# A change to a kernel

A Trainium2 kernel in raw Bass. Each change is traced through the code before it is run; then its result is given, and at the end why.

## The inputs

From the reference program:

~~~python
kernel_name = 'mk_recurrent_d1_jaxref_r8_c19768'
_drawn_inputs = setup_inputs
def setup_inputs(seed: int=0):
    np.random.seed(seed)
    _w = jnp.asarray
    def _L0_attn_setup():
        import jax, jax.numpy as jnp
        import numpy as np
        B, S, E, H = (2, 256, 256, 16)
        NOPE, ROPE, VD = (128, 64, 128)
        QH = NOPE + ROPE
        LORA = 64
        ROPE_THETA = 10000.0
        EPS = 1e-06
        def _rope(xp, cos, sin):
            d2 = xp.shape[-1] // 2
            x1, x2 = (xp[..., :d2], xp[..., d2:])
            return jnp.concatenate([x1 * cos - x2 * sin, x2 * cos + x1 * sin], axis=-1)
        key = jax.random.key(seed)
        ks = jax.random.split(key, 5)
        sd = lambda n: 1.0 / np.sqrt(n)
        return {'x': jax.random.normal(ks[0], (B, S, E), jnp.float32), 'wq': jax.random.normal(ks[1], (E, H * QH), jnp.float32) * sd(E), 'wkv_a': jax.random.normal(ks[2], (E, LORA + ROPE), jnp.float32) * sd(E), 'wkv_b': jax.random.normal(ks[3], (LORA, H * (NOPE + VD)), jnp.float32) * sd(LORA), 'wo': jax.random.normal(ks[4], (H * VD, E), jnp.float32) * sd(H * VD), 'kv_norm_scale': jnp.ones((LORA,), jnp.float32)}
    _L0_attn_in = _L0_attn_setup()
    def _L0_ffn_setup():
        import jax, jax.numpy as jnp
        import numpy as np
        HIDDEN = 256
        INTER = 704
        B, S = (2, 256)
        def _ternary(key, shape):
            return jax.random.randint(key, shape, -1, 2).astype(jnp.float32)
        key = jax.random.key(seed)
        ks = jax.random.split(key, 7)
        x = jax.random.normal(ks[0], (B, S, HIDDEN), dtype=jnp.float32)
        gate_w = _ternary(ks[1], (INTER, HIDDEN))
        up_w = _ternary(ks[2], (INTER, HIDDEN))
        down_w = _ternary(ks[3], (HIDDEN, INTER))
        gate_s = jax.random.uniform(ks[4], (INTER,), minval=0.01, maxval=0.1, dtype=jnp.float32)
        up_s = jax.random.uniform(ks[5], (INTER,), minval=0.01, maxval=0.1, dtype=jnp.float32)
        down_s = jax.random.uniform(ks[6], (HIDDEN,), minval=0.01, maxval=0.1, dtype=jnp.float32)
        return {'x': x, 'gate_w': gate_w, 'up_w': up_w, 'down_w': down_w, 'gate_s': gate_s, 'up_s': up_s, 'down_s': down_s}
    _L0_ffn_in = _L0_ffn_setup()
    _d = {'L0_attn_x': _L0_attn_in['x'], 'L0_attn_wq': _L0_attn_in['wq'], 'L0_attn_wkv_a': _L0_attn_in['wkv_a'], 'L0_attn_wkv_b': _L0_attn_in['wkv_b'], 'L0_attn_wo': _L0_attn_in['wo'], 'L0_attn_kv_norm_scale': _L0_attn_in['kv_norm_scale'], 'L0_ffn_gate_w': _L0_ffn_in['gate_w'], 'L0_ffn_up_w': _L0_ffn_in['up_w'], 'L0_ffn_down_w': _L0_ffn_in['down_w'], 'L0_ffn_gate_s': _L0_ffn_in['gate_s'], 'L0_ffn_up_s': _L0_ffn_in['up_s'], 'L0_ffn_down_s': _L0_ffn_in['down_s']}
    _x0 = _d['L0_attn_x']
    _d['L0_attn_x'] = jax.random.normal(jax.random.fold_in(jax.random.key(seed), 1), (1, 2048, 256), dtype=_x0.dtype)
    del _x0
    return _d
def setup_inputs(seed=0):
    import zlib
    import numpy as np
    out = dict(_drawn_inputs(seed))
    spreads = {'L0_attn_kv_norm_scale': (1.0, 0.6)}
    factors = {'L0_ffn_up_s': 2.809}
    for name, (base, spread) in spreads.items():
        noise = np.random.default_rng([zlib.crc32(name.encode()), seed]).standard_normal(out[name].shape)
        drawn = base * np.exp(spread * noise) if base else spread * noise
        out[name] = jnp.asarray(drawn.astype(out[name].dtype))
    for name, factor in factors.items():
        out[name] = (out[name] * factor).astype(out[name].dtype)
    return out
~~~

## The kernel

This version passes the check below. Parts that the changes do not touch are left out, as marked.

~~~python
from contextlib import ExitStack
import concourse.bass as bass
import concourse.mybir as mybir
F32 = mybir.dt.float32
F32R = mybir.dt.float32r
F16 = mybir.dt.float16
BF16 = mybir.dt.bfloat16
ALU = mybir.AluOpType
ACT = mybir.ActivationFunctionType
AX = mybir.AxisListType
P = 128
S, E = 2048, 256
H, NOPE, ROPE, VD, LORA = 16, 128, 64, 128, 64
INTER = 704
# ... lines 15 to 17 left out
NT = S // P
KE = E // P
BANK = 512
BLK = BANK // P
NG = NT // BLK
PAIRS = H // 2
QW = 2 * (NOPE + ROPE)
KVW = 2 * (NOPE + VD)
IT = -(-INTER // P)
SBANKS = 5
VW = 2 * LORA + 1
HALF = NT // 2
LAG = 2
PU = 2 * HALF
NU = PAIRS * PU
W0 = HALF * P
W12 = (HALF + 1) * P
TILE_ORDER = [t for k in range(HALF) for t in (NT - 1 - k, k)]
def step_of(u):
    return u % PU // 2
# ... lines 38 to 49 left out
def banks(u, m):
    n1 = -(-width(u, 1) // BANK)
    return (range(0, 2), range(2, 2 + n1), range(2 + n1, SBANKS))[m]
SPLIT, BY_ACT, BY_DVE = "split", "act", "dve"
class Slots:
    def __init__(self, base=None):
        self.kinds, self.counts, self.at = [], [], {}
        self.count = dict(base or {"ready": 0, "hi": 0, "act": 0, "dve": 0})
    def add(self, name, kind):
        self.count["ready"] += 1
        if kind == SPLIT:
            self.count["hi"] += 1
# ... lines 62 to 65 left out
    def after(self, kind, name):
        return self.counts[self.at[name]][kind]
class Steps:
    def __init__(self, names):
        self.names = names
        self.index = {n: i + 1 for i, n in enumerate(names)}
    def after(self, name):
        return self.index[name]
# ... lines 74 to 79 left out
KIND.update({f"q{h}{g}": SPLIT for h in "AB" for g in range(NG)})
KIND.update({f"outT{q}": SPLIT for q in range(NG)})
KIND.update({f"outP{q}{h}": BY_DVE for q in range(NG) for h in "ab"})
FFN_UP = [("up", w, k, half) for w in range(2) for k in range(KE) for half in range(2)]
FFN_DOWN = [("down", i) for i in range(IT // 2)]
FFN_PREP = FFN_UP + FFN_DOWN
KIND.update({"up": SPLIT, "down": SPLIT})
JOBS_BEFORE = {3: ["outP2a", "outP2b"], 4: ["outT3"], 5: ["outP3a"], 6: ["outP3b"]}
JOBS_OWN = {0: ["qB2"], 1: ["qA1"], 2: ["qB1"], 7: ["wvo"], 8: ["outT0"], 11: ["outP0a", "outP0b"], 12: ["outT1"],
# ... lines 89 to 97 stand in the diff
    if 0 <= u < NU:
        last = pair == PAIRS - 1
        jobs += [(name, pair - 1) for name in JOBS_BEFORE.get(k, ())] if pair > 0 else [(name, pair) for name in JOBS_FIRST.get(k, ())]
        jobs += [(name, pair) for name in JOBS_OWN.get(k, ()) if (name, pair) not in OUT_LAST.values()]
        if last:
            done = sum(n for i, n in FFN_COUNT.items() if i < k)
            jobs += FFN_PREP[done:done + FFN_COUNT.get(k, 0)]
        else:
            jobs += [(name, pair + 1) for name in JOBS_NEXT.get(k, ())]
# ... lines 107 to 112 left out
for u in range(-1, NU):
# ... lines 114 to 116 left out
for name in OUT_LAST.values():
# ... lines 118 to 120 left out
def after(kind, name):
    return slots_of(name).after(kind, name)
GROUP_ORDER = (3, 0, 2, 1)
def rope(g):
    return [f"rope{g}.{i}" for i in range(3)]
def side(h, g):
    return [f"{h}{g}hi", f"{h}{g}lo"]
POOL_KEY = [[f"rms{n}"] + [f"kr{n}.{i}" for i in range(6)] for n in range(NG)]
POOL_W = ["wpe_hi", "wpe_lo", "wkvs"]
# ... lines 130 to 140 stand in the diff
    steps = [(name, pair) for name in POOL_OWN.get(k, ())]
    if last:
        steps += POOL_FFN.get(k, [])
# ... lines 144 to 150 stand in the diff
    return NG * pair + GROUP_ORDER.index(g)
def scores_through(u, m=2):
    return 3 * u + m + 1
def queries_free(head, g, pair):
    if pair == 0:
        return 0
    return scores_through((pair - 1) * PU + (PU // 2 if g in (3, 0) else PU) - 2 + head)
def mla_gated_ffn_kernel(nc, x, wq, wkv_a, wkv_b, wo, kv_scale, gate_w, up_w, down_w, gate_s, up_s,
                         down_s, cos_in, sin_in, cosT_in, sinT_in, out):
    with ExitStack() as ctx:
        def sem(name):
            return ctx.enter_context(nc.semaphore(name))
        def sb(name, shape, dt=F32, where=ctx):
            return where.enter_context(nc.sbuf_tensor(name, shape, dt))
        xT_hi = sb("xT_hi", [P, KE, S], F32R)
        xT_lo = sb("xT_lo", [P, KE, S], F32R)
        acc = sb("acc", [P, NT, E])
        ident = sb("ident", [P, P])
        attn = ExitStack()
        def ab(name, shape, dt=F32):
# ... lines 171 to 180 stand in the diff
        wqT = ab("wqT", [P, 2, KE, P])
        wkvs = ab("wkvs", [P, KVW])
        wkT = ab("wkT", [P, 2, LORA])
        wvT = ab("wvT", [P, 2, 2, P])
        wo_sb = ab("wo_sb", [P, 2, E])
        Q_hi, Q_lo = [[None, None], [None, None]], [[None, None], [None, None]]
        for part, groups in enumerate(("30", "21")):
            for head in range(2):
                Q_hi[head][part] = ab(f"Q{'AB'[head]}{groups}_hi", [P, 2, BANK], F32R)
                Q_lo[head][part] = ab(f"Q{'AB'[head]}{groups}_lo", [P, 2, BANK], F32R)
        K_hi, K_lo = ab("K_hi", [P, S], F32R), ab("K_lo", [P, S], F32R)
        def queries(q, head, g):
            i = GROUP_ORDER.index(g)
            return q[head][i // 2][:, i % 2, :]
# ... lines 195 to 201 left out
        kcat = ub("kcat", [P, NT, 2 * LORA])
        kn = ub("kn", [P, NT, LORA])
        cos_sb = ub("cos_sb", [P, NT, ROPE // 2])
        sin_sb = ub("sin_sb", [P, NT, ROPE // 2])
        sq = ub("sq", [P, BLK, LORA])
        krope_c = ub("krope_c", [P, NT, ROPE])
        krope_s = ub("krope_s", [P, NT, ROPE])
        krot = ub("krot", [P, NT, ROPE])
# ... lines 210 to 218 left out
        prob0 = ab("prob0", [P, 2, W0])
        prob12 = ab("prob12", [P, 2, W12])
        hl0 = ab("hl0", [P, 2, 2 * W0], F16)
        hl12 = ab("hl12", [P, 2, 2 * W12], F16)
        pT0 = ab("pT0", [P, 2, 2 * HALF, P], F16)
        pT12 = ab("pT12", [P, 2, 2 * (HALF + 1), P], F16)
        o_tiles = ab("o_tiles", [P, 2, BLK, P])
        oT_hi = ab("oT_hi", [P, BANK], F32R)
        oT_lo = ab("oT_lo", [P, BANK], F32R)
        v = ab("v", [P, NT, VW + 1], F16)
        ones = ab("ones", [P, 1])
        wvo_hi = ab("wvo_hi", [P, E], F32R)
        wvo_lo = ab("wvo_lo", [P, E], F32R)
        scale_sb = ab("scale_sb", [LORA, 1])
        mask = ab("mask", [P, P], BF16)
        identb = ab("identb", [P, P], BF16)
        part_max = ab("part_max", [P, 2, 2])
        neg_max = ab("neg_max", [P, 4])
        rinv = ab("rinv", [P, 2, 4])
# ... lines 238 to 243 left out
        up_scale = fb("up_scale", [P, 2, IT])
# ... lines 245 to 260 left out
        x_loaded = [sem(f"x_loaded{n}") for n in range(NG)]
        consts_loaded = sem("consts_loaded")
        tables_loaded = [sem(f"tables_loaded{g}") for g in range(NG)]
        wq_loaded, wkv_loaded, wo_loaded = sem("wq_loaded"), sem("wkv_loaded"), sem("wo_loaded")
        slot_ready, hi_done = sem("slot_ready"), sem("hi_done")
        act_freed, dve_freed = sem("act_freed"), sem("dve_freed")
        pool_done = sem("pool_done")
# ... lines 268 to 271 left out
        swapped, rope_b = sem("swapped"), sem("rope_b")
# ... lines 273 to 275 left out
        turned0, turned12 = [[sem(f"turned{m}_even"), sem(f"turned{m}_odd")] for m in ("0", "12")]
# ... lines 277 to 311 left out
        def _(sp):
            xv = x[0].rearrange("(t p) d -> p t d", p=P)
            for n in range(NG):
                sp.dma_start(acc[:, BLK * n:BLK * n + BLK, :], xv[:, BLK * n:BLK * n + BLK, :]).then_inc(x_loaded[n], 16)
            def load(pair):
                wqv = wq.rearrange("(k e) n -> e k n", k=KE)
                sp.dma_start(wq_sb[:], wqv[:, :, pair * QW:(pair + 1) * QW]).then_inc(wq_loaded, 16)
                sp.dma_start(wkvs[0:LORA, :], wkv_b[:, pair * KVW:(pair + 1) * KVW]).then_inc(wkv_loaded, 16)
            def load_wo(pair):
                wov = wo.rearrange("(h d) n -> d h n", d=VD)
                sp.dma_start(wo_sb[:], wov[:, pair * 2:pair * 2 + 2, :]).then_inc(wo_loaded, 16)
            def load_ffn():
                whole = INTER // P
                rest = INTER - whole * P
                sp.wait_ge(pool_done, POOL.after("down_zero"))
                for w, src in enumerate((gate_w, up_w)):
                    sp.dma_start(up_raw[:, w, 0:whole, :], src[0:whole * P, :].rearrange("(t p) e -> p t e", p=P)).then_inc(ffn_loaded, 16)
                    sp.dma_start(up_raw[0:rest, w, whole, :], src[whole * P:INTER, :]).then_inc(ffn_loaded, 16)
                for w, src in enumerate((gate_s, up_s)):
                    with nc.allow_non_contiguous_dma(reason="scales, one value to a partition"):
                        sp.dma_start(up_scale[:, w, 0:whole], src[0:whole * P].rearrange("(t p) -> p t", p=P)).then_inc(ffn_loaded, 16)
                        sp.dma_start(up_scale[0:rest, w, whole:whole + 1], src[whole * P:INTER].rearrange("(p o) -> p o", o=1)).then_inc(ffn_loaded, 16)
                sp.dma_start(down_raw[:, :, 0:INTER], down_w.rearrange("(k p) i -> p k i", p=P)).then_inc(ffn_loaded, 16)
                with nc.allow_non_contiguous_dma(reason="scales, one value to a partition"):
                    sp.dma_start(down_scale[:], down_s.rearrange("(k p) -> p k", p=P)).then_inc(ffn_loaded, 16)
            def load_tables(g):
                sp.dma_start(cosT[:, query_cols(g)], cosT_in[:, query_cols(g)]).then_inc(tables_loaded[g], 16)
                sp.dma_start(sinT[:, query_cols(g)], sinT_in[:, query_cols(g)]).then_inc(tables_loaded[g], 16)
            def swap(g, pair):
                half = ROPE // 2
                sp.wait_ge(hi_done, after("hi", (f"qB{g}", pair)))
                n = group_no(g, pair)
                if n >= 1:
                    before = GROUP_ORDER[(n - 1) % NG], (n - 1) // NG
# ... lines 346 to 352 stand in the diff
                    sp.wait_ge(pv_done, scores_through(u - 2, 0))
                sp.dma_start_transpose(pT0[:, u % 2], hl0[:, u % 2, :]).then_inc(turned0[u % 2], 16)
            def turn_rest(u):
                sp.wait_ge(lo_dve, u + 1)
                sp.wait_ge(pool_done, POOL.after(("rest", u)))
                if u >= 2:
                    sp.wait_ge(pv_done, scores_through(u - 2, 2))
                sp.dma_start_transpose(pT12[:, u % 2], hl12[:, u % 2, :]).then_inc(turned12[u % 2], 16)
            load(0)
            load_wo(0)
            for g in GROUP_ORDER[:2]:
                load_tables(g)
            for g in GROUP_ORDER[:2]:
                swap(g, 0)
            for g in GROUP_ORDER[2:]:
# ... lines 368 to 377 stand in the diff
                    sp.wait_ge(pool_done, POOL.after(("wpe_lo", pair)))
                    load(pair + 1)
# ... lines 380 to 386 stand in the diff
            yv = out[0].rearrange("(t p) d -> p t d", p=P)
            for u in range(2 * NG):
                sp.wait_ge(y_done, u + 1)
                sp.dma_start(yv[:, 2 * u:2 * u + 2, :], y[:, u % 2]).then_inc(stored[u % 2], 16)
            for done in stored:
                sp.wait_ge(done, 16 * NG)
        @block.tensor
        def _(pe_eng):
# ... lines 395 to 416 left out
            def prep_job(name, pair):
                ps = slot((name, pair))
                if name == "wqT":
                    pe_eng.wait_ge(wq_loaded, 16 * (pair + 1))
                    for h in range(2):
                        for k in range(KE):
                            c = h * (NOPE + ROPE)
                            last = nc.tensor.transpose(ps[:, (h * KE + k) * P:(h * KE + k + 1) * P], wq_sb[:, k, c:c + NOPE], ident[:])
                elif name == "wkvT":
                    pe_eng.wait_ge(pool_done, POOL.after(("wkvs", pair)))
                    for i in range(4):
                        last = nc.tensor.transpose(ps[:, i * P:(i + 1) * P], wkvs[:, i * P:(i + 1) * P], ident[:])
                elif name == "wabs":
                    pe_eng.wait_ge(act_freed, after("act", ("wkvT", pair)))
                    for k in range(KE):
                        for h in range(2):
                            c = k * P + h * LORA
                            last = nc.tensor.matmul(ps[:, c:c + LORA], wqT[:, h, k, :], wkT[:, h, :], start=True, stop=True)
                else:
                    h, g = "AB".index(name[1]), int(name[2])
                    pe_eng.wait_ge(dve_freed, after("dve", ("wabs", pair)))
                    pe_eng.wait_ge(pool_done, POOL.after(("wpe_lo", pair)))
                    if pair == 0:
                        pe_eng.wait_ge(dve_freed, after("dve", ("xT", g, KE - 1)))
                    c = query_cols(g)
                    last = exact(ps, [(wc_hi[:, k, h, :], wc_lo[:, k, h, :], xT_hi[:, k, c], xT_lo[:, k, c]) for k in range(KE)])
                last.then_inc(slot_ready, 1)
            def out_job(name, pair):
                ps = slot((name, pair))
                if name == "wvo":
                    pe_eng.wait_ge(wo_loaded, 16 * (pair + 1))
                    for h in range(2):
                        last = nc.tensor.matmul(ps[:, 0:E], wvT[:, pair % 2, h, :], wo_sb[:, h, :], start=(h == 0), stop=(h == 1))
# ... lines 450 to 452 left out
                if name.startswith("outT"):
                    pe_eng.wait_ge(norm_done, (pair * PU + 4 * q + 4) // 2)
# ... lines 455 to 463 left out
            def ffn_job(name):
                ps = slot(name)
                if name in FFN_UP:
                    _, w, k, half = name
                    pe_eng.wait_ge(pool_done, POOL.after(f"up_scaled{w}"))
                    for j in range(IT // 2):
                        last = nc.tensor.transpose(ps[:, j * P:(j + 1) * P], up_raw[:, w, half * (IT // 2) + j, k * P:(k + 1) * P], ident[:])
                else:
                    pe_eng.wait_ge(pool_done, POOL.after("down_scaled"))
# ... lines 473 to 484 left out
            def scores(u, m):
                pair, k = u // PU, step_of(u)
                head, t, w, k0 = head_of(u), tile_of(u, m), width(u, m), first_key(m)
                if u >= 1:
                    pe_eng.wait_ge(exp_done, scores_through(u - 1, max(i for i in range(3) if set(banks(u - 1, i)) & set(banks(u, m)))))
                if k % (HALF // 2) == 0 and m != 1:
                    g = t // BLK
                    pe_eng.wait_ge(dve_freed, after("dve", (f"q{'AB'[head]}{g}", pair)))
                    if pair == 0 and head == 0 and g in GROUP_ORDER[:2]:
                        pe_eng.wait_ge(queries_split, GROUP_ORDER.index(g) + 1)
                    else:
                        pe_eng.wait_ge(pool_done, POOL.after((f"{'AB'[head]}{g}lo", pair)))
                q = slice(t % BLK * P, (t % BLK + 1) * P)
                q_hi, q_lo = queries(Q_hi, head, t // BLK), queries(Q_lo, head, t // BLK)
                for i, b in enumerate(banks(u, m)):
                    c0 = i * BANK
                    c = min(BANK, w - c0)
                    ends = c0 + c == w and m > 0
                    for j, (a, kk) in enumerate(((q_hi, K_hi), (q_hi, K_lo), (q_lo, K_hi))):
                        mm = nc.tensor.matmul(s_ps[:, b, 0:c], a[:, q], kk[:, k0 + c0:k0 + c0 + c],
                                              start=(j == 0), stop=(j == 2 and not ends))
                    if ends:
                        mm = nc.tensor.matmul(s_ps[:, b, c - P:c], identb[:], mask[:], start=False, stop=True)
                mm.then_inc(scores_ready, 1)
            def weigh(u, m):
# ... lines 510 to 514 left out
                c0 = (LORA + 1) * (2 * head_of(u) + m // 2)
                whole, part = o_ps[:, c0:c0 + LORA + 1], o_ps[:, c0:c0 + LORA]
                for b in range(n):
                    kb = first_key(m) // P + b
                    nc.tensor.matmul(whole, pT[:, b, :], v[:, kb, 0:LORA + 1], start=(m != 1 and b == 0), stop=False)
                    nc.tensor.matmul(part, pT[:, b, :], v[:, kb, LORA + 1:VW], start=False, stop=False)
                    last = nc.tensor.matmul(whole, pT[:, n + b, :], v[:, kb, 0:LORA + 1], start=False, stop=(m > 0 and b == n - 1))
                last.then_inc(pv_done, 1)
            def setup_job(name):
                ps = slot(name)
                n = name[1]
                if name[0] == "xT":
                    k = name[2]
                    pe_eng.wait_ge(xn_done, BLK * (n + 1))
                    for j in range(BLK):
                        last = nc.tensor.transpose(ps[:, j * P:(j + 1) * P], acc[:, BLK * n + j, k * P:(k + 1) * P], ident[:])
                elif name[0] == "kv":
                    pe_eng.wait_ge(wkva_done, 2)
                    pe_eng.wait_ge(dve_freed, after("dve", ("xT", n, KE - 1)))
                    for j in range(BLK):
                        last = exact(ps[:, j * P:(j + 1) * P], [(*a, wkva_hi[:, k, :], wkva_lo[:, k, :]) for k, a in enumerate(x_tile(BLK * n + j))])
                else:
                    pe_eng.wait_ge(kcat_done, n + 1)
                    pe_eng.wait_ge(pool_done, POOL.after(f"kr{n}.5"))
                    for j in range(BLK):
                        last = nc.tensor.transpose(ps[:, j * P:(j + 1) * P], kcat[:, BLK * n + j, :], ident[:])
                last.then_inc(slot_ready, 1)
            def gate_up(j):
# ... lines 543 to 545 left out
                if j == 0:
                    pe_eng.wait_ge(exp_done, 3 * NU)
                    pe_eng.wait_ge(dve_freed, after("dve", FFN_DOWN[-1]))
                c = slice(n * BANK, (n + 1) * BANK)
# ... lines 550 to 554 left out
                if j in OUT_LAST:
                    out_job(*OUT_LAST[j])
            pe_eng.wait_ge(pool_done, POOL.after("ident"))
            for _ in range(WARM_UP):
                nc.tensor.transpose(o_ps[:, 0:P], ident[:], ident[:])
            for name in SETUP_ORDER:
                if name[0] in ("xT", "kv", "K"):
                    setup_job(name)
                else:
# ... lines 564 to 575 stand in the diff
                    weigh(u - LAG, 2)
                for name in jobs_at(u):
                    job(name)
                for j in range(*EARLY.get(u, (0, 0))):
                    gate_up(j)
            def down(n):
                pe_eng.wait_ge(hid_lo_done, IT * (n + 1))
                if n == 0:
                    pe_eng.wait_ge(norm_done, NU // 2)
# ... lines 585 to 594 left out
            for j in range(max(stop for _, stop in EARLY.values()), NG * IT):
# ... lines 596 to 598 left out
            down(NG - 1)
        @block.scalar
        def _(act):
            def copy(dst, src):
                return nc.scalar.activation(dst, src, ACT.Copy)
# ... lines 604 to 606 left out
            def prep_job(name, pair):
                ps = slot_of((name, pair))
                if name == "wqT":
                    copy(wqT[:].rearrange("p h k e -> p (h k e)"), ps).then_inc(act_freed, 1)
                elif name == "wkvT":
                    blocks = ps.rearrange("p (h v c) -> p h v c", h=2, v=2)
                    copy(wkT[:], blocks[:, :, 0, 0:LORA])
                    copy(wvT[:, pair % 2, 0, 0:LORA], blocks[:, 0, 1, 0:LORA])
                    copy(wvT[:, pair % 2, 1, LORA:P], blocks[:, 1, 1, 0:LORA]).then_inc(act_freed, 1)
                elif name == "wabs":
                    copy(wc_hi[:, :, :, ROPE:P], ps[:, 0:KE * P].rearrange("p (k h c) -> p k h c", k=KE, h=2)).then_inc(hi_done, 1)
# ... lines 618 to 628 stand in the diff
            def out_job(name, pair):
                if name == "wvo":
                    copy(wvo_hi[:], slot_of((name, pair))[:, 0:E]).then_inc(hi_done, 1)
                elif name.startswith("outT"):
                    copy(oT_hi[:], slot_of((name, pair))).then_inc(hi_done, 1)
            def ffn_job(name):
                ps = slot_of(name)
                if name == FFN_UP[0]:
                    act.wait_ge(pool_done, POOL.after(("B1lo", PAIRS - 1)))
                    act.wait_ge(scores_ready, scores_through((PAIRS - 1) * PU + PU // 2 - 1))
                if name in FFN_UP:
                    _, w, k, half = name
                    c = IT // 2 * P
                    copy(upT_hi[:, w, k, half * c:(half + 1) * c], ps[:, 0:c]).then_inc(hi_done, 1)
                else:
                    i = name[1]
                    copy(downT_hi[:, 2 * i:2 * i + 2, :].rearrange("p t e -> p (t e)"), ps).then_inc(hi_done, 1)
            def job(name):
                if name in FFN_PREP:
                    ffn_job(name)
                elif name[0].startswith("out") or name[0] == "wvo":
                    out_job(*name)
                else:
                    prep_job(*name)
# ... lines 653 to 662 stand in the diff
                    act.wait_ge(pool_done, POOL.after(("low", u - 2)))
                elif m > 0 and u >= 2:
                    act.wait_ge(lo_dve, u - 1)
                    act.wait_ge(pool_done, POOL.after(("rest", u - 2)))
                r = (2 * u + m // 2) % 4
                nc.scalar.activation(prob_of(u, m), score_bank(u, m), ACT.Exp, bias=neg_max[:, r:r + 1]).then_inc(exp_done, 1)
            def prob_high(u, m):
                act.wait_ge(exp_done, scores_through(u, m))
                if u >= 2:
                    act.wait_ge(turned_sem(u - 2, m), turned_count(u - 2))
                copy(halves_of(u, m)[:, 0:width(u, m)], prob_of(u, m)).then_inc(prob_hi, 1)
# ... lines 674 to 677 left out
            for name in SETUP_ORDER:
                if name[0] == "xT":
                    _, n, k = name
                    copy(xT_hi[:, k, n * BANK:(n + 1) * BANK], slot_of(name)).then_inc(hi_done, 1)
                elif name[0] == "kv":
                    n = name[1]
                    copy(kraw[:, BLK * n:BLK * n + BLK, :].rearrange("p t c -> p (t c)"), slot_of(name)).then_inc(act_freed, 1)
                elif name[0] == "K":
                    _, n = name
                    copy(K_hi[:, n * BANK:(n + 1) * BANK], slot_of(name)).then_inc(hi_done, 1)
# ... lines 688 to 692 left out
            for u in range(NU + 1):
                if u < NU:
# ... lines 695 to 700 left out
                if u < NU:
                    pair, k = divmod(u, PU)
                    if k in ROPE_B_OWN:
                        rope_of_b(ROPE_B_OWN[k], pair)
                    if k in ROPE_B_NEXT and pair < PAIRS - 1:
                        rope_of_b(ROPE_B_NEXT[k], pair + 1)
                    prob_high(u, 1)
                    prob_high(u, 2)
            def hidden_hi(j):
# ... lines 710 to 713 left out
                copy(hid_hi[:, n % 2, it, :], hid[:, j % 2, :]).then_inc(hid_hi_done, 1)
# ... lines 715 to 720 left out
            for j in range(NG * IT):
# ... lines 722 to 725 left out
                if j in OUT_LAST:
                    out_job(*OUT_LAST[j])
# ... lines 728 to 736 left out
        def _(dve):
# ... lines 738 to 742 left out
            def lo_of(name, dst, hi, cols=slice(0, BANK)):
                dve.wait_ge(hi_done, after("hi", name))
                nc.vector.tensor_tensor(dst, slot_bank(name)[:, cols], hi, ALU.subtract).then_inc(dve_freed, 1)
            def wabs_lo_of(name):
                dve.wait_ge(hi_done, after("hi", name))
                nc.vector.tensor_tensor(wc_lo[:, :, :, ROPE:P], slot_bank(name)[:, 0:KE * P].rearrange("p (k h c) -> p k h c", k=KE, h=2),
                                        f32(wc_hi[:, :, :, ROPE:P]), ALU.subtract).then_inc(dve_freed, 1)
            def query_lo(name):
                h, g = "AB".index(name[0][1]), int(name[0][2])
                dve.wait_ge(hi_done, after("hi", name))
                nc.vector.tensor_tensor(queries(Q_lo, h, g)[ROPE:P, :], slot_bank(name)[ROPE:P, :], f32(queries(Q_hi, h, g)[ROPE:P, :]),
                                        ALU.subtract).then_inc(dve_freed, 1)
            def out_job(name, pair):
# ... lines 756 to 763 left out
                high, low = TILE_ORDER[4 * q + 2 * half:4 * q + 2 * half + 2]
                tiles = acc[:, low:high + 1:high - low, :]
                dve.wait_ge(slot_ready, after("ready", (name, pair)))
                ps = slot_bank((name, pair)).rearrange("p (t e) -> p t e", t=2)
                nc.vector.tensor_tensor(tiles, ps, tiles, ALU.add).then_inc(dve_freed, 1)
# ... lines 769 to 785 left out
            def row_max(u, m):
                src = score_bank(u, m)
                r = (2 * u + m // 2) % 4
                dve.wait_ge(scores_ready, scores_through(u, m))
                if m == 2:
                    nc.vector.tensor_reduce(neg_max[:, r:r + 1], src, AX.X, ALU.max, negate=True).then_inc(max_ready, 1)
                    return
                nc.vector.tensor_reduce(part_max[:, u % 2, m:m + 1], src, AX.X, ALU.max).then_inc(part_done, 1)
# ... lines 794 to 801 left out
            def normalise(u):
# ... lines 803 to 807 left out
                nc.vector.reciprocal(r, o[:, :, :, LORA]).then_inc(recip_done, 1)
                dve.wait_ge(recip_done, n + 1)
                q, j = divmod(k // 2, 2)
                if j == 0 and (q >= 2 or pair > 0):
                    dve.wait_ge(slot_ready, after("ready", (f"outT{(q - 2) % NG}", pair - (q < 2))))
                nc.vector.tensor_tensor(o_tiles[:, q % 2, 2 * j:2 * j + 2, :].rearrange("p t (h c) -> p h t c", h=2), o[:, :, :, 0:LORA],
                                        r.unsqueeze(3).to_broadcast([P, 2, 2, LORA]), ALU.mult).then_inc(norm_done, 1)
# ... lines 815 to 823 left out
            def normalise_x(n):
                dve.wait_ge(pool_done, POOL.after(f"rstd{n}"))
                for t in range(BLK * n, BLK * n + BLK):
                    nc.vector.tensor_scalar(acc[:, t, :], acc[:, t, :], mv[:, t, 0:1], rstd[:, t:t + 1],
                                            ALU.subtract, ALU.mult).then_inc(xn_done, 1)
# ... lines 829 to 832 left out
            def squares(n):
# ... lines 834 to 836 left out
                then_wait(nc.vector.tensor_tensor(sq[:], ckv, ckv, ALU.mult))
                then_wait(nc.vector.tensor_reduce(ss[:, tiles], sq[:], AX.X, ALU.add))
                nc.vector.tensor_scalar(ms_eps[:, tiles], ss[:, tiles], 1.0 / LORA, EPS_RMS, ALU.mult, ALU.add).then_inc(ms_ready, 1)
            def values_and_keys(n):
                tiles = slice(BLK * n, BLK * n + BLK)
                dve.wait_ge(pool_done, POOL.after(f"rms{n}"))
                then_wait(nc.vector.tensor_tensor(kn[:, tiles, :], kraw[:, tiles, 0:LORA],
                                                  rms[:, tiles].unsqueeze(2).to_broadcast([P, BLK, LORA]), ALU.mult))
                then_wait(nc.vector.tensor_copy(v[:, tiles, 0:LORA], kn[:, tiles, :]))
                nc.vector.tensor_tensor(v[:, tiles, LORA + 1:VW], kn[:, tiles, :], v[:, tiles, 0:LORA], ALU.subtract)
                nc.vector.tensor_scalar(kcat[:, tiles, ROPE:P], kn[:, tiles, :], SCALE, None, ALU.mult).then_inc(kcat_done, 1)
# ... lines 848 to 850 left out
            def split_first(g):
                src = pe[0:ROPE, group_no(g, 0) % 2, :]
                hi, lo = queries(Q_hi, 0, g)[0:ROPE, :], queries(Q_lo, 0, g)[0:ROPE, :]
                dve.wait_ge(pool_done, POOL.after((f"rope{g}.2", 0)))
                then_wait(nc.vector.tensor_copy(hi, src))
                nc.vector.tensor_tensor(lo, src, f32(hi), ALU.subtract).then_inc(queries_split, 1)
# ... lines 857 to 893 left out
            def hidden(j):
# ... lines 895 to 897 left out
                nc.vector.tensor_tensor(hid[:, j % 2, :], s_ps[:, 2 * (j % 2) + 1, :], silu_g[:, j % 2, :], ALU.mult).then_inc(hid_done, 1)
                if j in OUT_LAST:
                    out_job(*OUT_LAST[j])
            for u in range(-1, NU + LAG + 1):
                if u == NU + LAG:
# ... lines 903 to 906 left out
                if u + 1 < NU:
                    row_max(u + 1, 0)
                    row_max(u + 1, 1)
                if u <= NU:
                    for name in jobs_at(u - 1):
                        job(name)
                if 0 <= u < NU:
                    prob_low(u, 3 - smaller(u))
                if u + 1 < NU:
                    row_max(u + 1, 2)
            def finish(u):
# ... lines 918 to 921 left out
                nc.vector.tensor_tensor(y[:, u % 2], gate[:, u % 2], acc[:, tiles, :], ALU.mult).then_inc(gated, 1)
# ... lines 923 to 926 left out
            for j in range(NG * IT):
# ... lines 928 to 932 left out
            for u in range(2 * NG - 4, 2 * NG):
                finish(u)
        @block.gpsimd
        def _(pool):
            def run(name, issue, *waits):
                value = POOL.after(name)
                if value > 1:
                    pool.wait_ge(pool_done, value - 1)
                for s, n in waits:
                    pool.wait_ge(s, n)
                issue().then_inc(pool_done, 1)
            def tt(dst, a, b, op):
                return lambda: nc.gpsimd.tensor_tensor(dst, a, b, op)
            def memset(ap, value):
                return lambda: nc.gpsimd.memset(ap, value)
            def weight_step(name, pair):
                pew = wq_sb[:].rearrange("p k (h c) -> p k h c", h=2)[:, :, :, NOPE:NOPE + ROPE]
                if name == "wpe_hi":
                    free = ((slot_ready, after("ready", ("qB1", pair - 1))),) if pair > 0 else ()
                    run((name, pair), tt(wc_hi[:, :, :, 0:ROPE], pew, ones[:].unsqueeze(2).unsqueeze(3).to_broadcast([P, KE, 2, ROPE]), ALU.mult),
                        (wq_loaded, 16 * (pair + 1)), *free)
                elif name == "wpe_lo":
                    run((name, pair), tt(wc_lo[:, :, :, 0:ROPE], pew, wc_hi[:, :, :, 0:ROPE].bitcast(F32), ALU.subtract))
                else:
                    run((name, pair), tt(wkvs[0:LORA, :], wkvs[0:LORA, :], scale_sb[:].to_broadcast([LORA, KVW]), ALU.mult),
                        (wkv_loaded, 16 * (pair + 1)), (consts_loaded, 64))
            def rope_step(name, pair):
                g, i = int(name[4]), int(name[6])
                n = group_no(g, pair)
# ... lines 962 to 968 stand in the diff
                else:
                    run((name, pair), tt(turned, turned, q_swap[:], ALU.add))
# ... lines 971 to 977 stand in the diff
                    added = ((rope_b, n + 1),) if head else ()
                    run((name, pair), tt(hi, src, ones[0:ROPE, :].to_broadcast([ROPE, BANK]), ALU.mult), *free, *added)
                else:
                    run((name, pair), tt(lo, src, hi.bitcast(F32), ALU.subtract))
            def ffn_step(name):
                if name == "up_zero":
                    run(name, memset(up_raw[:, :, IT - 1, :], 0.0))
                elif name == "up_scale_zero":
                    run(name, memset(up_scale[:], 0.0))
                elif name == "down_zero":
                    run(name, memset(down_raw[:, :, INTER:IT * P], 0.0))
                elif name == "down_scaled":
                    run(name, tt(down_raw[:], down_raw[:], down_scale[:].unsqueeze(2).to_broadcast([P, KE, IT * P]), ALU.mult), (ffn_loaded, 16 * 10))
                else:
                    w = int(name[-1])
                    run(name, tt(up_raw[:, w], up_raw[:, w], up_scale[:, w, :].unsqueeze(2).to_broadcast([P, IT, E]), ALU.mult), (ffn_loaded, 16 * 10))
            def step(name):
                if isinstance(name, str):
                    ffn_step(name)
                elif name[0].startswith("rope"):
                    rope_step(*name)
                elif name[0] in POOL_W:
                    weight_step(*name)
                else:
                    split_step(*name)
            def prob_low(u, m):
                w = width(u, m)
                both = halves_of(u, m)
                run(("rest" if m else "low", u), tt(both[:, w:2 * w], prob_of(u, m), both[:, 0:w], ALU.subtract), (prob_hi, scores_through(u, m)))
            def rotate(name, src, dst, c_buf, s_buf, n, *waits):
                half = ROPE // 2
# ... lines 1009 to 1014 left out
                run(name(0), tt(whole(c_buf), whole(src), table(cos_sb, 2), ALU.mult), *waits)
                run(name(1), tt(part(s_buf, 0), part(src, 1), table(sin_sb, 1), ALU.mult))
                run(name(2), tt(part(s_buf, 1), part(src, 0), table(sin_sb, 1), ALU.mult))
                run(name(3), tt(part(dst, 0), part(c_buf, 0), part(s_buf, 0), ALU.subtract))
                run(name(4), tt(part(dst, 1), part(c_buf, 1), part(s_buf, 1), ALU.add))
            def key_scale(n):
                c = slice(BLK * n, BLK * n + BLK)
                run(f"rms{n}", tt(rms[:, c], ms_eps[:, c], minus_half[:], ALU.pow), (ms_ready, n + 1))
            def rotate_key(n):
                c = slice(BLK * n, BLK * n + BLK)
                rotate(lambda i: f"kr{n}.{i}", kraw[:, c, LORA:P], krot[:, c, :], krope_c[:, c, :], krope_s[:, c, :], n,
                       (act_freed, after("act", ("kv", n))), (consts_loaded, 64))
                run(f"kr{n}.5", lambda: nc.gpsimd.tensor_scalar(kcat[:, c, 0:ROPE], krot[:, c, :], SCALE, 1.0, ALU.mult, ALU.mult))
            run("half", memset(minus_half[:], -0.5))
            run("ones", memset(ones[:], 1.0))
            run("ident0", memset(ident[:], 0.0))
            run("ident", lambda: nc.gpsimd.affine_select(out=ident[:], in_=ident[:], compare_op=ALU.not_equal, fill=1.0,
                                                         base=0, pattern=[[-1, P]], channel_multiplier=1))
            run("wkvs0", memset(wkvs[LORA:P, :], 0.0))
            run("wvT0", memset(wvT[:], 0.0))
            run("v1", memset(v[:, :, LORA:LORA + 1], 1.0))
            run("identb", lambda: nc.gpsimd.tensor_copy(identb[:], ident[:]))
            run("mask0", memset(mask[:], 0.0))
            run("mask", lambda: nc.gpsimd.affine_select(out=mask[:], in_=mask[:], compare_op=ALU.is_ge, fill=MASKED,
                                                        base=0, pattern=[[-1, P]], channel_multiplier=1))
            for n in range(NG):
                c = slice(BLK * n, BLK * n + BLK)
                run(f"rstd{n}", tt(rstd[:, c], var_eps[:, c], minus_half[:], ALU.pow), (var_ready, n + 1))
# ... lines 1043 to 1048 left out
            for name in rope(3):
                rope_step(name, 0)
            key_scale(2)
            rotate_key(2)
            key_scale(3)
            rotate_key(3)
            for name in side("B", 3):
                split_step(name, 0)
            for name in rope(0):
                rope_step(name, 0)
            for name in side("B", 0):
# ... lines 1060 to 1067 stand in the diff
                if j == 0:
                    pool.wait_ge(pool_done, POOL.after(("rest", NU - 1)))
                pool.wait_ge(hid_hi_done, j + 1)
                nc.gpsimd.tensor_tensor(hid_lo[:, n % 2, it, :], hid[:, j % 2, :], hid_hi[:, n % 2, it, :].bitcast(F32), ALU.subtract).then_inc(hid_lo_done, 1)
_INS = ["L0_attn_x", "L0_attn_wq", "L0_attn_wkv_a", "L0_attn_wkv_b", "L0_attn_wo", "L0_attn_kv_norm_scale",
        "L0_ffn_gate_w", "L0_ffn_up_w", "L0_ffn_down_w", "L0_ffn_gate_s", "L0_ffn_up_s", "L0_ffn_down_s"]
def kernel(**inputs):
    import numpy as _np
    import concourse.bacc as _bacc
# ... lines 1077 to 1079 left out
    inv = (1.0 / _np.float32(10000.0) ** (_np.arange(0, ROPE, 2, dtype=_np.float32) / _np.float32(ROPE))).astype(_np.float32)
# ... lines 1081 to 1083 left out
    sign = _np.repeat(_np.float32([-1, 1, -1, 1]), ROPE // 2)[:, None]
# ... lines 1085 to 1091 left out
    for name in ("cos_dram", "sin_dram"):
        args.append(nc.dram_tensor(name, (S, ROPE // 2), F32, kind="ExternalInput").ap())
    for name in ("cosT_dram", "sinT_dram"):
        args.append(nc.dram_tensor(name, (P, S), F32, kind="ExternalInput").ap())
# ... lines 1096 to 1099 left out
~~~

## The check

Each version is built for the chip and then run in the instruction-level simulator with its race detector on. The run must end, and the outputs must be finite and agree with the reference within bounds. A version can fail by a data race, a semaphore race, a deadlock, NaN or inf, wrong values, a read of memory that it has not written, or a refusal by the build. The simulator fills memory that was never written with NaN and refuses most reads of bytes that still belong to an earlier tile.

## Change 1, to the kernel above

~~~diff
--- before.py
+++ after.py
@@ -89,9 +89,9 @@
             13: ["outP1a", "outP1b"], 14: ["outT2"]}
 JOBS_NEXT = {4: ["wqT"], 5: ["wkvT"], 6: ["wabs"], 7: ["qA3"], 8: ["qB3"], 9: ["qA0"], 10: ["qB0"], 15: ["qA2"]}
 JOBS_FIRST = {0: ["qA2"]}
-FFN_COUNT = {7: 1, 8: 1, 9: 2, 10: 2, 12: 1, 14: 2, 15: 2}
+FFN_COUNT = {8: 1, 9: 2, 10: 2, 12: 1, 13: 1, 14: 2, 15: 2}
 EARLY = {PU * PAIRS - 1: (0, 2), PU * PAIRS: (2, 4)}
-OUT_LAST = {j: (name, PAIRS - 1) for j, name in ((0, "outT2"), (1, "outP2a"), (2, "outP2b"), (5, "outT3"), (7, "outP3a"), (8, "outP3b"))}
+OUT_LAST = {j: (name, PAIRS - 1) for j, name in ((0, "outP1b"), (1, "outT2"), (2, "outP2a"), (3, "outP2b"), (5, "outT3"), (7, "outP3a"), (8, "outP3b"))}
 def jobs_at(u):
     pair, k = divmod(u, PU)
     jobs = []
@@ -130,11 +130,12 @@
 POOL_SETUP = ["half", "ones", "ident0", "ident", "wkvs0", "wvT0", "v1", "identb", "mask0", "mask"] + [
     f"rstd{n}" for n in range(NG)] + [(w, 0) for w in POOL_W] + POOL_KEY[0] + POOL_KEY[1] + [(r, 0) for r in rope(3)] + POOL_KEY[2] + POOL_KEY[3] + [
     (r, 0) for r in side("B", 3) + rope(0) + side("B", 0)]
-POOL_NEXT = {1: ["wkvs"], 6: ["wpe_hi", "wpe_lo"], 9: rope(3)[:1], 10: rope(3)[1:], 11: rope(0)[:1] + side("A", 3), 12: rope(0)[1:] + ["B3hi"],
-             13: ["B3lo"] + side("A", 0), 14: side("B", 0)}
-POOL_OWN = {1: rope(2)[:1], 2: rope(2)[1:], 3: rope(1)[:1] + side("A", 2), 4: rope(1)[1:] + ["B2hi"], 5: ["B2lo"] + side("A", 1), 6: side("B", 1)}
-POOL_FFN = {4: ["up_zero", "up_scale_zero", "down_zero"], 6: ["up_scaled0"], 7: ["up_scaled1"], 8: ["down_scaled"]}
-ROPE_B_OWN, ROPE_B_NEXT = {4: 2, 6: 1}, {12: 3, 14: 0}
+POOL_NEXT = {1: ["wkvs"], 3: ["wpe_hi"], 4: ["wpe_lo"], 9: ["rope3.0"], 10: ["rope3.1", "rope3.2"], 11: side("A", 3), 12: ["rope0.0", "B3hi"],
+             13: ["rope0.1", "rope0.2"], 14: side("A", 0) + ["B3lo"], 15: side("B", 0)}
+POOL_OWN = {1: ["rope2.0"], 2: ["rope2.1", "rope2.2"], 3: side("A", 2), 4: ["rope1.0", "B2hi"], 5: ["rope1.1", "rope1.2"], 6: side("A", 1) + ["B2lo"],
+            7: side("B", 1)}
+POOL_FFN = {5: ["up_zero", "up_scale_zero", "down_zero"], 7: ["up_scaled0"], 8: ["up_scaled1"], 9: ["down_scaled"]}
+ROPE_B_OWN, ROPE_B_NEXT = {4: 2, 7: 1}, {12: 3, 15: 0}
 def steps_at(u):
     pair, k = divmod(u, PU)
     last = pair == PAIRS - 1
@@ -144,7 +145,7 @@
     else:
         steps += [(name, pair + 1) for name in POOL_NEXT.get(k, ())]
     return steps
-POOL = Steps(POOL_SETUP + [name for u in range(NU) for name in [("low", u), ("rest", u)] + steps_at(u)])
+POOL = Steps(POOL_SETUP + [name for u in range(NU) for name in [("low", u)] + steps_at(u)[:1] + [("rest", u)] + steps_at(u)[1:]])
 def query_cols(g):
     return slice(g * BANK, (g + 1) * BANK)
 def group_no(g, pair):
@@ -171,10 +172,10 @@
             return sb(name, shape, dt, attn)
         cosT = ab("cosT", [P, S])
         sinT = ab("sinT", [P, S])
-        q_pe = ab("q_pe", [P, BANK])
+        q_pe = ab("q_pe", [P, 2, BANK])
         q_swap = ab("q_swap", [P, BANK])
         pe = ab("pe", [P, 2, BANK])
-        pe_b = ab("pe_b", [LORA, 2, BANK])
+        pe_b = ab("pe_b", [LORA, BANK])
         wq_sb = ab("wq_sb", [P, KE, QW])
         wc_hi = ab("wc_hi", [P, KE, 2, P], F32R)
         wc_lo = ab("wc_lo", [P, KE, 2, P], F32R)
@@ -346,7 +347,7 @@
                     sp.wait_ge(pool_done, POOL.after((f"rope{before[0]}.2", before[1])))
                 for i in range(4):
                     a, b = slice(i * half, (i + 1) * half), slice((i ^ 1) * half, (i ^ 1) * half + half)
-                    sp.dma_start(q_swap[a, :], q_pe[b, :]).then_inc(swapped, 16)
+                    sp.dma_start(q_swap[a, :], q_pe[b, n % 2, :]).then_inc(swapped, 16)
             def turn_first(u):
                 sp.wait_ge(pool_done, POOL.after(("low", u)))
                 if u >= 2:
@@ -368,10 +369,10 @@
                 load_tables(g)
             for u in range(NU):
                 pair, k = divmod(u, PU)
+                turn_first(u)
                 for name in jobs_at(u - 1):
                     if name[0].startswith("qB"):
                         swap(int(name[0][2:]), name[1])
-                turn_first(u)
                 turn_rest(u)
                 if pair < PAIRS - 1 and k == 0:
                     sp.wait_ge(slot_ready, after("ready", ("wabs", pair)))
@@ -380,7 +381,7 @@
                 if pair < PAIRS - 1 and k == 8:
                     sp.wait_ge(slot_ready, after("ready", ("wvo", pair)))
                     load_wo(pair + 1)
-                if pair == PAIRS - 1 and k == 4:
+                if pair == PAIRS - 1 and k == 5:
                     load_ffn()
             sp.wait_ge(pv_done, 3 * NU)
             sp.dma_start(x_in[:], xv).then_inc(x_again, 16)
@@ -564,12 +565,16 @@
                     prep_job(*name)
             pe_eng.wait_ge(dve_freed, SETUP.count["dve"])
             for u in range(-1, NU + LAG):
+                first = (u + 1) % PU == 0
                 if u + 1 < NU:
                     scores(u + 1, 0)
-                    scores(u + 1, 1)
+                    if not first:
+                        scores(u + 1, 1)
                 if u >= LAG:
                     weigh(u - LAG, 0)
                 if u + 1 < NU:
+                    if first:
+                        scores(u + 1, 1)
                     scores(u + 1, 2)
                 if u >= LAG:
                     weigh(u - LAG, 1)
@@ -618,11 +623,11 @@
                 else:
                     h, g = "AB".index(name[1]), int(name[2])
                     n = group_no(g, pair)
-                    if n >= 1:
-                        before = GROUP_ORDER[(n - 1) % NG], (n - 1) // NG
-                        act.wait_ge(swapped, 64 * n)
+                    if n >= 2:
+                        before = GROUP_ORDER[(n - 2) % NG], (n - 2) // NG
+                        act.wait_ge(swapped, 64 * (n - 1))
                         act.wait_ge(pool_done, POOL.after((f"rope{before[0]}.0", before[1])))
-                    copy(q_pe[h * ROPE:(h + 1) * ROPE, :], ps[0:ROPE, :])
+                    copy(q_pe[h * ROPE:(h + 1) * ROPE, n % 2, :], ps[0:ROPE, :])
                     if pair > 0:
                         act.wait_ge(scores_ready, queries_free(h, g, pair))
                     copy(queries(Q_hi, h, g)[ROPE:P, :], ps[ROPE:P, :]).then_inc(hi_done, 1)
@@ -653,10 +658,10 @@
             def rope_of_b(g, pair):
                 n = group_no(g, pair)
                 act.wait_ge(pool_done, POOL.after((f"rope{g}.2", pair)))
-                if n >= 2:
-                    before = GROUP_ORDER[(n - 2) % NG], (n - 2) // NG
+                if n >= 1:
+                    before = GROUP_ORDER[(n - 1) % NG], (n - 1) // NG
                     act.wait_ge(pool_done, POOL.after((f"B{before[0]}lo", before[1])))
-                copy(pe_b[:, n % 2, :], pe[ROPE:P, n % 2, :]).then_inc(rope_b, 1)
+                copy(pe_b[:], pe[ROPE:P, n % 2, :]).then_inc(rope_b, 1)
             def exponentials(u, m):
                 act.wait_ge(max_ready, 2 * u + 1 + m // 2)
                 if m == 0 and u >= 2:
@@ -962,7 +967,7 @@
                 turned = pe[:, n % 2, :]
                 if i == 0:
                     done = ((queries_split, n - 1),) if 2 <= n < 4 else ()
-                    run((name, pair), tt(turned, q_pe[:], cosT[:, query_cols(g)], ALU.mult), (hi_done, after("hi", (f"qB{g}", pair))),
+                    run((name, pair), tt(turned, q_pe[:, n % 2, :], cosT[:, query_cols(g)], ALU.mult), (hi_done, after("hi", (f"qB{g}", pair))),
                         (tables_loaded[g], 32), *done)
                 elif i == 1:
                     run((name, pair), tt(q_swap[:], q_swap[:], sinT[:, query_cols(g)], ALU.mult), (swapped, 64 * (n + 1)))
@@ -971,7 +976,7 @@
             def split_step(name, pair):
                 head, g = "AB".index(name[0]), int(name[1])
                 n = group_no(g, pair)
-                src = (pe_b if head else pe)[0:ROPE, n % 2, :]
+                src = pe_b[:] if head else pe[0:ROPE, n % 2, :]
                 hi, lo = queries(Q_hi, head, g)[0:ROPE, :], queries(Q_lo, head, g)[0:ROPE, :]
                 if name.endswith("hi"):
                     free = ((scores_ready, queries_free(head, g, pair)),) if pair > 0 else ()
@@ -1060,8 +1065,10 @@
                 split_step(name, 0)
             for u in range(NU):
                 prob_low(u, 0)
+                for name in steps_at(u)[:1]:
+                    step(name)
                 prob_low(u, smaller(u))
-                for name in steps_at(u):
+                for name in steps_at(u)[1:]:
                     step(name)
             for j in range(NG * IT):
                 n, it = divmod(j, IT)
~~~

### Trace

1. Hunks in order.
- `FFN_COUNT` moves one job from k=7 to k=13. `OUT_LAST` gains `outP1b` at j=0, and `outT2`, `outP2a`, `outP2b` shift to j=1, 2, 3.
- `POOL_NEXT`, `POOL_OWN`, `POOL_FFN`, `ROPE_B_*` are rescheduled. `POOL` puts one step between `low` and `rest`.
- `q_pe` becomes [P,2,BANK], and `pe_b` becomes [LORA,BANK].
- `swap` reads `q_pe[b, n % 2, :]`. SP issues `turn_first` before swaps, and `load_ffn` moves to k=5.
- PE delays `scores(u+1,1)` behind `weigh(u-LAG,0)` when `(u+1)%16==0`.
- ACT `prep_job` waits on n-2, and `rope_of_b` waits on n-1.
- Pool reads `q_pe[:, n % 2, :]` and `pe_b[:]`, and its loop is split around `rest`.

2. FFN counts. The old sum is 1+1+2+2+1+2+2=11 and the new sum is 1+2+2+1+1+2+2=11. `FFN_PREP` has 8+3=11 entries (IT=6), so none is dropped. Job 0 now runs at k=8 and waits `up_scaled0`, a k=7 step. Job 4 is the first with w=1 and runs at k=10; `up_scaled1` is at k=8. `FFN_DOWN[0]` is job 8 at k=14, and `down_scaled` is at k=9. Every scaling precedes its transposes.

3. Does `OUT_LAST` break the oT chain? `outP1b` is removed from k=13 by `not in OUT_LAST.values()` and issued after `gate_up(0)` at PE u=127. The job after it is `outT2`. ACT's `oT_hi` overwrite follows the slot_ready of `outT2`, if `slot_of` waits as its use implies (body left out). PE matmuls complete in program order, so `outP1b` has by then read oT. `outP2a` at j=2 needs both halves of `outT2`, written at j=1 by ACT and DVE.

4. Can that j=1 position hang? `gate_up(2)` and `gate_up(3)` are issued at PE u=128, before `weigh(127,·)` at u=129, and reuse the `s_ps` banks of j=0 and j=1. DVE's `hidden(0)` and `hidden(1)` must therefore already precede anything needing `weigh(127)`; lines 903 to 906 are left out. `outT2` needs norm_done (112+12)//2=62, through u=123, which does not depend on that weigh. PE, ACT and DVE all key on the same j, so slot order stays one order, if lines 118 to 120 add the slots in dict order. No cycle is visible.

5. Single `pe_b`. `rope_of_b` n waits for B lo of n-1. Pool order inside a pair:
- B2hi k4, B2lo k6, B1hi k7, B1lo k7, B3hi k12, B3lo k14, B0hi k15, B0lo k15.
- ACT copies are at k4 (g2), k7 (g1), k12 (g3), k15 (g0).

g1 waits B2lo (k6), g3 waits B1lo (k7), g0 waits B3lo (k14), and the next pair's g2 waits B0lo (k15). Each reader has finished before the overwrite. In setup, g0 (n=1) waits B3lo, which Pool issues before `rope(0)`.

6. B1hi at k7 and B0hi at k15 are first steps and now sit before `rest`. Does ACT's copy need that same `rest`? In iteration u `rope_of_b` precedes `prob_high(u,1)`. The printed exponential wait asks for `rest` of u-2. For u=7 the copy wants rope1.2 (k5) and B2lo (k6), both earlier. For u=15 it wants rope0.2 (k13) and B3lo (k14). `rest(7)` then waits for prob_hi, which follows the copy. Lines 695 to 700 are left out; with exponentials of u there is no circle.

7. `q_pe` double buffer. The writer of n waits `swapped >= 64*(n-1)` and rope(n-2).0. Groups 0 to n-2 contribute exactly 64*(n-1). Could group n-1's DMAs fill the count early? Swap n-1 waits rope(n-2).2, which follows rope(n-2).1 and its wait for 64*(n-1). So those increments cannot mix. First trip: n=2 waits 64 and rope3.0. Middle: n=4 (qA3 at k7) waits rope2.0 (k1) and 192. Last: n=31 waits 1920 and rope0.0 of pair 7. Rope .0 waits hi_done of qB for its own group.

8. `q_swap` is still single. Swap n waits rope(n-1).2 and rope n.1 waits 64*(n+1). SP swaps g2 at k1, g1 at k3, g3 at k9, g0 at k11. Pool takes .1 at k2, k5, k10, k13. rope2.1 at k2 is before `rest(2)`; its swap is issued at SP k1 before `turn_rest(1)`, needing hi_done of a k0 job and rope0.2 of k13. Swap g1 at k3 needs rope2.2, issued after `rest(2)`; SP has already passed `turn_rest(2)`. No cycle.

9. `pe` reuse. rope1.0 at k4 writes the half of g0, whose B0hi ended at k15. rope3.0 at k9 replaces g2, copied before B2hi (k4). rope0.0 at k12 replaces g1, copied before B1hi (k7), and precedes B3hi, which reads `pe_b`. rope2.0 at k1 replaces g3, copied at k12. For pair 0 the `queries_split` wait still covers `split_first`.

10. Queries reach the scores in time. u=8 needs A2lo (k3) and A1lo (k6). u=9 needs B2lo (k6) and B1lo (k7), waited on in PE iteration 8. B1lo needs `rest(7)`, whose inputs come from scores of 7. u=16 needs A3lo (k11) and A0lo (k14); u=17 needs B3lo (k14) and B0lo (k15). Overwrites keep `queries_free`: A3 at k11 and A0 at k14 need scores through u=6, B3 and B0 through u=7.

11. `wpe_hi` at k3 instead of k6. It overwrites `wc_hi[..0:ROPE]`, last read by qB1 at k2, and waits slot_ready of qB1. `wpe_lo` follows at k4. The data load is issued by SP at k0, and `wq_loaded` is waited on. The later load waits `wpe_lo` and `wabs`.

12. PE reorder. For u=15 the order is scores(16,0), weigh(13,0), scores(16,1), scores(16,2), weigh(13,1). weigh(13,0) depends on low(13), not on scores of 16. `scores_ready` and `pv_done` each keep order 0, 1, 2. m=1 skips the query wait, but it shares m=0's row (`r` uses m//2), and m=0 is still first. At u=-1 no weigh exists.

13. FFN memory. The declarations of `up_raw` and `down_raw` are left out. The zero steps still follow rope1.2, after the tables, `q_pe` and `q_swap` die. `upT_hi` still waits B1lo and the first-half scores. `q_pe` plus 2048 bytes and `pe_b` minus 2048 leave the total unchanged. SP's `load_ffn` at k5 waits `down_zero`, whose Pool predecessors need only swap g1 from SP k3 and work of iterations up to 5. Shapes agree: `pe_b[:]` is [64,512], and `q_pe[:, n % 2, :]` is [128,512] in SBUF, legal for Pool.

14. `POOL` and the Pool loop agree: low, first step, rest, remaining steps. At k=0 both slices are empty, so each `value - 1` wait matches issue order.

15. Forecast: a pass. The riskiest new access is ACT's overwrite of the single `pe_b`, closed by `act.wait_ge(pool_done, POOL.after((f"B{before[0]}lo", before[1])))` with n-1. The remaining doubt lies in unseen memory overlays and the unseen tail order on DVE and ACT around j=0 to 3.

Verdict before the run: it passes the check (chance of passing: 87 in 100).

### Result

The version passed the check. It also gave the right result on a Trainium2 chip.

## Why change 1 passed

A near version failed with a data race:

~~~text
RaceCondition: Single-core race (core 0)
WRITE(up_scale) without proper synchronization with prior op READ(q_pe) that updates swapped to 2000, but this WRITE only waited on swapped >= 1984. The prior op is SDMA packets on HWDGE queue of SP (qSPDynamicHW) engines 0,1,2,3,4,5,6,7,8,9,10,11,12,13,14,15 (#391 on engine 0).
Prior Instruction I-1100 :  SP DMACopy wait:S[pool_done]>=505 out=[dt.float32@q_swap_set:[[512, 32], [1, 512]]] in=[dt.float32@q_pe_set+33280:[[1024, 32], [1, 512]]] queue=qSPDynamicHW mode=Copy oob_is_err=True cce_op=AluOpType.bypass single_packet=False ant_dge_precooked=False  update:S[swapped]+=16
[cut]
~~~

From that version to this one:

~~~diff
--- before.py
+++ after.py
@@ -90,7 +90,7 @@
 JOBS_NEXT = {4: ["wqT"], 5: ["wkvT"], 6: ["wabs"], 7: ["qA3"], 8: ["qB3"], 9: ["qA0"], 10: ["qB0"], 15: ["qA2"]}
 JOBS_FIRST = {0: ["qA2"]}
-FFN_COUNT = {7: 1, 8: 1, 9: 2, 10: 2, 12: 1, 14: 2, 15: 2}
+FFN_COUNT = {8: 1, 9: 2, 10: 2, 12: 1, 13: 1, 14: 2, 15: 2}
 EARLY = {PU * PAIRS - 1: (0, 2), PU * PAIRS: (2, 4)}
-OUT_LAST = {j: (name, PAIRS - 1) for j, name in ((0, "outT2"), (1, "outP2a"), (2, "outP2b"), (5, "outT3"), (7, "outP3a"), (8, "outP3b"))}
+OUT_LAST = {j: (name, PAIRS - 1) for j, name in ((0, "outP1b"), (1, "outT2"), (2, "outP2a"), (3, "outP2b"), (5, "outT3"), (7, "outP3a"), (8, "outP3b"))}
 def jobs_at(u):
     pair, k = divmod(u, PU)
@@ -135,5 +135,5 @@
 POOL_OWN = {1: ["rope2.0"], 2: ["rope2.1", "rope2.2"], 3: side("A", 2), 4: ["rope1.0", "B2hi"], 5: ["rope1.1", "rope1.2"], 6: side("A", 1) + ["B2lo"],
             7: side("B", 1)}
-POOL_FFN = {4: ["up_zero", "up_scale_zero", "down_zero"], 6: ["up_scaled0"], 7: ["up_scaled1"], 8: ["down_scaled"]}
+POOL_FFN = {5: ["up_zero", "up_scale_zero", "down_zero"], 7: ["up_scaled0"], 8: ["up_scaled1"], 9: ["down_scaled"]}
 ROPE_B_OWN, ROPE_B_NEXT = {4: 2, 7: 1}, {12: 3, 15: 0}
 def steps_at(u):
@@ -382,5 +382,5 @@
                     sp.wait_ge(slot_ready, after("ready", ("wvo", pair)))
                     load_wo(pair + 1)
-                if pair == PAIRS - 1 and k == 4:
+                if pair == PAIRS - 1 and k == 5:
                     load_ffn()
             sp.wait_ge(pv_done, 3 * NU)
~~~

The easiest place to break is FFN storage laid over attention buffers. The near version's message names that pair: the write of `up_scale` against the swap DMA's read of `q_pe`.

`rope1.1` of the last pair is group 31 and waits `(swapped, 64 * (n + 1))`, which is 2048. `rope2.1`, group 30, waits only 1984. The near version kept `up_scale_zero` at k=4, while `rope1.1` sits at k=5. Pool had therefore waited only for 1984, and the first of group 31's four swap DMAs raises `swapped` to 2000: exactly the message's numbers.

This version's `POOL_FFN = {5: [...]}` puts the zeroing behind `rope1.1` and `rope1.2` in `steps_at(5)`. `run` waits `pool_done` at `value - 1`, so all four swap reads are covered.

In the original kernel the zeroing at k=4 was safe because `rope(1)[1:]` stood at k=4 ahead of it.

The rule comes from the message and from the Trainium skill's DMA page: of a DMA's own completion count only the full value shows that it has finished, so here Pool's write over its source is put after it. The overlay itself is not printed; the message shows it.

The trace in hindsight. The forecast was right. Step 13 decided it with "The zero steps still follow rope1.2", and step 8 supplies the wait it needs, `64*(n+1)`, which is 2048 for group 31. The trace never joined the two, and step 15 named `pe_b` as the riskiest access instead of the bytes under `up_scale`. Steps 3, 4, 6 and 13 rested partly on left-out lines: `slot_of`, the DVE tail, ACT's loop and the FFN declarations. The pass settles the doubts about memory overlays and the tail order around j=0 to 3 for this version; the chip run gave the right result too.

To carry over. When rope steps are moved later in a schedule, check that every step that zeroes or reuses the storage of their inputs still comes after the step that waits for the last DMA's full count on those inputs, in the last pair above all.
